# A change to a kernel

A Trainium2 kernel in Tile for eight cores. Each change is traced through the code before it is run; then its result is given, and at the end why.

## The inputs

From the reference program:

~~~python
kernel_name = 'mk_xattn_ffn_d1_seqx_r4_282c24'
~~~

The reference program's inputs, by name, type and shape, before any split over the cores:

~~~text
x: bfloat16 [32, 256, 256]
ctx_1024: bfloat16 [32, 120, 256]
L0_xattn_Wq: bfloat16 [256, 256]
L0_xattn_Wk: bfloat16 [256, 256]
L0_xattn_Wv: bfloat16 [256, 256]
L0_xattn_Wp: bfloat16 [256, 256]
L0_xattn_bp: bfloat16 [256]
L0_ffn_norm_weight: bfloat16 [256]
L0_ffn_router_weight: bfloat16 [16, 256]
L0_ffn_router_bias: bfloat16 [16]
L0_ffn_fc1_weight: bfloat16 [16, 1024, 256]
L0_ffn_fc1_bias: bfloat16 [16, 1024]
L0_ffn_fc2_weight: bfloat16 [16, 256, 1024]
L0_ffn_fc2_bias: bfloat16 [16, 256]
~~~

## The kernel

This version passes the check below. Parts that the changes do not touch are left out, as marked.

~~~python
import numpy as np
import ml_dtypes
import concourse.replica_groups as rgs
from concourse import mybir, bass
from concourse.libnrt import PhysicalAddress
AF = mybir.ActivationFunctionType
ALU = mybir.AluOpType
AX = mybir.AxisListType
BF = mybir.dt.bfloat16
F32 = mybir.dt.float32
F16 = mybir.dt.float16
I32 = mybir.dt.int32
U32 = mybir.dt.uint32
CORES = ("core_a", "core_b", "hbm")
GROUP = [list(range(8))]
SCALE = 0.25
EPS = 1e-5
SAFE = 75.0
LIST = 128
ROW = 272
YROW = 260
NROUNDS = 6
FIRST = (0.02, 0.05, 0.075, 0.095, 0.115, 0.14, 0.2)
NT = 7
NDV = 4
EDGES = (-1.0,) + FIRST + (1.0,)
def const_tables():
# ... lines 28 to 47 left out
    late = {
# ... lines 49 to 68 left out
        "ubase": (f32([-128.0 * u for u in range(8)]), F32),
        "pw8": (f32([8.0 ** (1 - q) for q in range(NROUNDS + 1)]), F32),
    }
    return early, late
def input_shard_spec():
    return {
        "x": (CORES, None, None),
        "ctx_1024": (CORES, None, None),
        "L0_ffn_fc1_weight": (CORES, None, None),
        "L0_ffn_fc1_bias": (CORES, None),
        "L0_ffn_fc2_weight": (CORES, None, None),
        "L0_ffn_fc2_bias": (CORES, None),
    }
def kernel(tc, ins, outs):
    nc = tc.nc
    V, S, G, T = nc.vector, nc.scalar, nc.gpsimd, nc.tensor
# ... lines 85 to 87 left out
    zrows = nc.dram_tensor("zrows", [8, 128, 8, ROW], BF)
    ydr = [nc.dram_tensor(f"ydr{e}", [4097, YROW], BF) for e in range(2)]
    with nc.allow_low_precision(reason="counts up to 128 are exact in bf16"), tc.sbuf_pool(name="sb", bufs=1) as sb, tc.sbuf_pool(name="wk", bufs=2) as wk, \
            tc.psum_pool(name="ps", bufs=1) as pp:
        def m_ps(shape, dt=F32, name="m", tag=None):
            return pp.tile(shape, dt, name=name, tag="m", bufs=3)
        def s_ps(name="s"):
            return pp.tile([128, 2, 512], F32, name=name, tag="s", bufs=2)
        const = {}
        def load_consts(table, name):
# ... lines 98 to 107 left out
            t = sb.tile([128, at], F32, name=name)
            nc.sync.dma_start(out=t[:], in_=src[:])
            for k, (o, n, dt) in spans.items():
                v = t[:, o:o + n]
                const[k] = v if dt == F32 else v.bitcast(dt)
        early, late = const_tables()
        xt = sb.tile([128, 4, 2, 256], BF, name="xt")
        wq = sb.tile([128, 2, 256], BF, name="wq")
        wk_ = sb.tile([128, 2, 256], BF, name="wk_")
        wv = sb.tile([128, 2, 256], BF, name="wv")
        wpx = sb.tile([128, 2, 288], BF, name="wpx")
        ctx = sb.tile([120, 4, 256], BF, name="ctx")
        small = sb.tile([18, 256], BF, name="small")
# ... lines 121 to 135 left out
        bpx = sb.tile([1, 288], BF, name="bpx")
        nc.sync.dma_start(out=bpx[:, 0:256], in_=ins["L0_xattn_bp"].rearrange("(o d) -> o d", o=1))
        rb = sb.tile([1, 16], BF, name="rb")
        nc.sync.dma_start(out=rb[:], in_=ins["L0_ffn_router_bias"].rearrange("(o d) -> o d", o=1))
        wn = sb.tile([128, 4, 2048], BF, name="wn", tag="wnsel")
        w1n = [wn[:, e].rearrange("p (c d) -> p c d", c=8) for e in range(2)]
        w2n = [wn[:, 2 + e].rearrange("p (c f) -> p c f", c=2) for e in range(2)]
        b1 = sb.tile([128, 2, 8], BF, name="b1")
        b1f = sb.tile([128, 2, 8], F32, name="b1f")
        b2b = sb.tile([128, 2, 256], BF, name="b2b")
# ... lines 146 to 149 left out
        fin = sb.tile([128, 8, 8, 256], BF, name="fin")
        nc.sync.dma_start(out=b2b[:], in_=ins["L0_ffn_fc2_bias"].rearrange("(o e) d -> o e d", o=1).to_broadcast([128, 2, 256]))
        pidc = sb.tile([128, 1], F32, name="pidc")
# ... lines 153 to 155 left out
        onesb = sb.tile([128, 128], BF, name="onesb")
        V.memset(onesb[:], 1.0)
        warm = sb.tile([128, 1], F32, name="warm")
        S.activation(out=warm[:], in_=onesb[:, 0:1], func=AF.Exp)
        ET = mybir.EngineType
        busy = sb.tile([128, 512], BF, name="busy")
        V.memset(busy[:], 0.0)
        wmt = pp.tile([128, 512], F32, name="wmt", tag="wm", bufs=1)
        def pe_busy(n):
            for _ in range(n):
                T.matmul(wmt[:], lhsT=onesb[:], rhs=busy[:], start=True, stop=True)
        ctxT = [sb.tile([128, 4, 120], BF, name=f"ctxT{c}") for c in range(2)]
        kT = [[[sb.tile([128, 240], BF, name=f"kT{o}{a}{q}") for q in range(2)] for a in range(2)] for o in range(2)]
        wqc = sb.tile([128, 2, 256], BF, name="wqc")
        st1 = [sb.tile([128, 2, 6], F32, name=f"st1{b}") for b in range(4)]
        mv1 = [sb.tile([128, 2, 2], F32, name=f"mv1{b}") for b in range(4)]
        veps = [sb.tile([128, 2], F32, name=f"veps{b}") for b in range(4)]
        rstd = [sb.tile([128, 2], F32, name=f"rstd{b}") for b in range(4)]
        rsh = [sb.tile([128, 2, 2], BF, name=f"rsh{b}") for b in range(4)]
        xT = [sb.tile([128, 2, 256], BF, name=f"xT{b}") for b in range(4)]
        qT = [sb.tile([128, 2, 256], BF, name=f"qT{b}") for b in range(4)]
        vz = [sb.tile([120, 16, 17], BF, name=f"vz{b}") for b in range(4)]
        pb = [None] * 4
        held = {}
        late_acts = []
        deferring = [False]
        def act(fn):
            if deferring[0]:
                late_acts.append(fn)
            else:
                fn()
        def flush_acts():
            for fn in late_acts:
                fn()
            late_acts.clear()
        def split(dst_hi, dst_lo, src):
            V.tensor_copy(dst_hi, src)
            V.tensor_tensor(out=dst_lo, in0=src, in1=dst_hi, op=ALU.subtract)
        def stage_bn(b):
            for h in range(2):
                V.bn_stats(out=st1[b][:, h, :], in_=xt[:, b, h, :])
            for h in range(2):
                V.bn_aggr(out=mv1[b][:, h, :], in_=st1[b][:, h, :])
            V.tensor_scalar(out=veps[b][:], in0=mv1[b][:, :, 1], scalar1=EPS, scalar2=None, op0=ALU.add)
            G.tensor_tensor(out=rstd[b][:], in0=veps[b][:], in1=mhalf[:, 0:2], op=ALU.pow)
        def stage_xt(b):
            tp = m_ps([128, 2, 256], BF, "xtp")
            for kc in range(2):
                for h in range(2):
                    T.transpose(tp[:, kc, h * 128:(h + 1) * 128], xt[:, b, h, kc * 128:(kc + 1) * 128], ident)
            act(lambda: S.copy(xT[b][:], tp[:]))
        def stage_rsh(b):
            split(rsh[b][:, 0], rsh[b][:, 1], rstd[b][:])
        def stage_rb(b):
            rp = m_ps([128, 256], F32, "rp")
            for h in range(2):
                for a in range(2):
                    T.matmul(rp[:, h * 128:(h + 1) * 128], lhsT=rsh[b][:, a, h:h + 1].to_broadcast([128, 128]), rhs=ident, start=(a == 0), stop=(a == 1))
            rB = wk.tile([128, 256], F32, name="rB", tag="rB")
            act(lambda: S.copy(rB[:], rp[:]))
            held["rB", b] = rB
        def stage_q(b):
            qp = m_ps([128, 2, 256], F32, "qp")
            for oc in range(2):
                for kc in range(2):
                    T.matmul(qp[:, oc], lhsT=wqc[:, kc, oc * 128:(oc + 1) * 128], rhs=xT[b][:, kc], start=(kc == 0), stop=(kc == 1))
            held["qp", b] = qp
        def stage_qm(b):
            V.tensor_tensor(out=qT[b][:], in0=held["qp", b][:], in1=held["rB", b][:].unsqueeze(1).to_broadcast([128, 2, 256]), op=ALU.mult)
        def stage_v(b):
            vp = m_ps([120, 256], F32, "vp")
            for kc in range(2):
                T.matmul(vp[:], lhsT=ctxT[kc][:, b, :], rhs=wv[:, kc], start=(kc == 0), stop=(kc == 1))
            act(lambda: S.copy(vz[b][:, :, 0:16], vp[:].rearrange("p (h d) -> p h d", d=16)))
        smT = sb.tile([128, 2, 18], F32, name="smT")
        wr = sb.tile([128, 2, 16], F32, name="wr")
        wrb = sb.tile([128, 2, 2, 16], BF, name="wrb")
        wc = sb.tile([128, 2, 16], F32, name="wc")
        sq = sb.tile([128, 2, 16], F32, name="wsq")
        rs = sb.tile([128, 16], F32, name="rs")
        Rsq = sb.tile([128, 1], F32, name="Rsq")
        Re = sb.tile([128, 1], F32, name="Re")
        wpT = sb.tile([128, 2, 256], BF, name="wpT")
        rbb = sb.tile([128, 16], F32, name="rbb")
        bpT = sb.tile([128, 2], BF, name="bpT")
        pws = sb.tile([128, 2, 16], F32, name="pws")
        bws = sb.tile([1, 16], F32, name="bws")
        def stage_router(k):
# ... lines 244 to 265 left out
            elif k == 3:
# ... lines 267 to 283 left out
                split(bpx[:, 256:272], bpx[:, 272:288], bws[:])
            else:
                rt = m_ps([128, 128], F32, "rt4")
                for c in range(2):
                    T.matmul(rt[:, 48:64], lhsT=onesf, rhs=sq[:, c], start=(c == 0), stop=(c == 1))
                T.matmul(rt[:, 112:128], lhsT=onesb[0:1, :], rhs=rb[:], start=True, stop=True)
                V.tensor_scalar(out=rs[:], in0=rt[:, 48:64], scalar1=16.2 * 16.2, scalar2=1e-12, op0=ALU.mult, op1=ALU.add)
                V.tensor_copy(rbb[:], rt[:, 112:128])
# ... lines 292 to 295 left out
        rsum = [sb.tile([128, 16], F32, name=f"rsum{t}") for t in range(8)]
        OT = [sb.tile([128, 2, 128], BF, name=f"OT{t}") for t in range(8)]
        x1 = sb.tile([128, 8, 256], F32, name="x1")
        st2 = sb.tile([128, 8, 6], F32, name="st2")
        mv2 = [sb.tile([128, 2], F32, name=f"mv2{t}") for t in range(8)]
        u2 = [sb.tile([128, 2], F32, name=f"u2{b}") for b in range(4)]
        s2 = sb.tile([128, 8], F32, name="s2")
        rl = [sb.tile([128, 2, 16], F32, name=f"rl{b}") for b in range(4)]
        lge = sb.tile([128, 16, 8], F32, name="lge")
        x1r = sb.tile([128, 8, 256], F32, name="x1r")
        rows = sb.tile([128, 8, ROW], BF, name="rows")
        qkm = sb.tile([128, 2, 2], F32, name="qkm")
        qa = sb.tile([128, 2], F32, name="qa")
        qsq = sb.tile([128, 2, 1024], BF, name="qsq", tag="selq")
        ksq = sb.tile([128, 2, 480], BF, name="ksq", tag="gtk")
        def stage_ksq():
            for oc in range(2):
                for q in range(2):
                    G.tensor_tensor(out=ksq[:, oc, 240 * q:240 * q + 240], in0=kT[oc][0][q][:], in1=kT[oc][1][q][:], op=ALU.add)
                G.tensor_tensor(out=ksq[:, oc], in0=ksq[:, oc], in1=ksq[:, oc], op=ALU.mult)
        def stage_sq(b, eng=G):
            eng.tensor_tensor(out=qsq[:, :, b * 256:(b + 1) * 256], in0=qT[b][:], in1=qT[b][:], op=ALU.mult)
        def stage_bound(w, oc):
            src = ksq if w else qsq
            V.tensor_scalar(out=src[:, oc], in0=src[:, oc], scalar1=1.0, scalar2=0.0, op0=ALU.mult, op1=ALU.max, accum_out=qkm[:, w, oc:oc + 1])
        def stage_safe():
            G.tensor_tensor(out=qa[:], in0=qkm[:, 0], in1=qkm[:, 1], op=ALU.mult)
            G.tensor_tensor(out=qa[:], in0=qa[:], in1=const["phalf"].to_broadcast([128, 2]), op=ALU.pow)
        def stage_safe2():
            hs = sb.tile([128, 2, 8], F32, name="hs")
            V.tensor_tensor(out=hs[:], in0=const["hsel"].unsqueeze(1).to_broadcast([128, 2, 8]), in1=qa[:].unsqueeze(2).to_broadcast([128, 2, 8]), op=ALU.mult)
            held["hs"] = hs
        def stage_safe3():
            hs = held["hs"]
            hp_ = pp.tile([1, 16], F32, name="hsp", tag="s", bufs=2)
            T.matmul(hp_[:], lhsT=onesf[:, 0:1], rhs=hs[:].rearrange("p o h -> p (o h)"), start=True, stop=True)
            hb = sb.tile([1, 1], F32, name="hb")
            V.tensor_reduce(out=hb[:], in_=hp_[:], axis=AX.X, op=ALU.max)
            safe = sb.tile([1, 1], I32, name="safe")
            V.tensor_scalar(out=safe[:], in0=hb[:], scalar1=SAFE / SCALE, scalar2=None, op0=ALU.is_le)
            return safe
        def stage_p_max(t):
            b = t // 2
            h2 = t % 2
            Pq = wk.tile([128, 16, 120], BF, name="Pq", tag="big")
            mr = wk.tile([128, 16], F32, name="mr")
            for oc in range(2):
                for hf in range(2):
                    h0 = oc * 8 + hf * 4
                    sp = s_ps("spq")
                    for par in range(2):
                        for ii in range(2):
                            r0 = 32 * (2 * hf + ii)
                            T.matmul(sp[:, ii, par * 120:(par + 1) * 120], lhsT=qT[b][r0:r0 + 32, oc, h2 * 128:(h2 + 1) * 128], rhs=kT[oc][par][b // 2][r0:r0 + 32, b % 2 * 120:b % 2 * 120 + 120], start=True, stop=True)
                    sv_ = sp[:, :, 0:240].rearrange("p a (c s) -> p a c s", c=2)
                    m4 = mr[:, h0:h0 + 4].rearrange("p (a c) -> p a c", c=2)
                    V.tensor_reduce(out=m4, in_=sv_, axis=AX.X, op=ALU.max)
                    Sx = wk.tile([128, 2, 2, 120], F32, name="Sx", tag="rB")
                    V.tensor_tensor(out=Sx[:], in0=sv_, in1=m4.unsqueeze(3).to_broadcast([128, 2, 2, 120]), op=ALU.subtract)
                    S.activation(out=Pq[:, h0:h0 + 4, :], in_=Sx[:].rearrange("p a c s -> p (a c) s"), func=AF.Exp, scale=SCALE)
            P = wk.tile([120, 16, 128], BF, name="Pm", tag="big")
            for hf in range(2):
                pt = pp.tile([120, 8, 128], BF, name="pmt", tag="s", bufs=2)
# ... lines 359 to 363 left out
        def stage_s(k):
            b, oc, hf = k // 4, k // 2 % 2, k % 2
            sp = s_ps("sp")
            sps[k] = sp
            for par in range(2):
                for ii in range(2):
                    r0 = 32 * (2 * hf + ii)
                    T.matmul(sp[0:120, ii, par * 256:(par + 1) * 256], lhsT=kT[oc][par][b // 2][r0:r0 + 32, b % 2 * 120:b % 2 * 120 + 120], rhs=qT[b][r0:r0 + 32, oc], start=True, stop=True)
        def stage_e(k):
            b = k // 4
            if k % 4 == 0:
                pb[b] = wk.tile([120, 16, 256], BF, name="P", tag="big")
            S.activation(out=pb[b][:, 4 * (k % 4):4 * (k % 4) + 4, :], in_=sps[k][0:120].rearrange("p a (c q) -> p (a c) q", c=2), func=AF.Exp, scale=SCALE)
        def stage_o(t, P, h2, tail=False):
            op = pp.tile([128, 16, 17], F32, name="opt", tag="s", bufs=2) if tail else m_ps([128, 16, 17], F32, "op")
            for h in range(16):
                T.matmul(op[:, h, :], lhsT=P[:, h, h2 * 128:(h2 + 1) * 128], rhs=vz[t // 2][:, h, :], start=True, stop=True)
            On = wk.tile([128, 16, 16], BF, name="On")
            V.reciprocal(rsum[t][:], op[:, :, 16])
            V.tensor_tensor(out=On[:], in0=op[:, :, 0:16], in1=rsum[t][:].unsqueeze(2).to_broadcast([128, 16, 16]), op=ALU.mult)
            held["On", t] = On
        def stage_ot(t, tag="m", bufs=3):
            ot = pp.tile([128, 2, 128], BF, name="otp" + tag, tag=tag, bufs=bufs)
            for c in range(2):
                T.transpose(ot[:, c, :], held["On", t][:, c * 8:(c + 1) * 8, :].rearrange("p h d -> p (h d)"), ident)
            act(lambda: S.copy(OT[t][:], ot[:]))
        def stage_x1(t, h):
            stage_xp(t, h)
            stage_xd(t, h)
        def stage_xp(t, h, res=False):
            xp = m_ps([128, 288], F32, "xp")
            b = t // 2
            held["xp", t] = xp
            for c in range(2):
                T.matmul(xp[:], lhsT=OT[t][:, c, :], rhs=wpx[:, c], start=(c == 0), stop=False)
            for c in range(2):
                T.matmul(xp[:, 256:288], lhsT=xT[b][:, c, h * 128:(h + 1) * 128], rhs=wrb[:, c].rearrange("p a e -> p (a e)"), start=False, stop=False)
            if res:
                T.matmul(xp[:, 0:256], lhsT=ident, rhs=xt[:, b, h], start=False, stop=False)
            T.matmul(xp[:], lhsT=onesb[0:1, :], rhs=bpx[:], start=False, stop=True)
        def stage_xd(t, h, res=False):
            b = t // 2
            xp = held["xp", t]
            if res:
                V.bn_stats(out=st2[:, t, :], in_=xp[:, 0:256])
            else:
                V.tensor_tensor(out=x1[:, t, :], in0=xp[:, 0:256], in1=xt[:, b, h], op=ALU.add)
                V.bn_stats(out=st2[:, t, :], in_=x1[:, t, :])
            V.tensor_reduce(out=rl[b][:, h, :], in_=xp[:, 256:288].rearrange("p (a e) -> p e a", a=2), axis=AX.X, op=ALU.add)
            if res:
                late_acts.append(lambda: S.copy(x1[:, t, :], xp[:, 0:256]))
            V.bn_aggr(out=mv2[t][:], in_=st2[:, t, :])
            V.tensor_scalar(out=u2[b][:, h:h + 1], in0=mv2[t][:, 1:2], scalar1=EPS * EPS / (1.0 + EPS), scalar2=None, op0=ALU.add)
        def stage_s2(b):
            G.tensor_tensor(out=s2[:, 2 * b:2 * b + 2], in0=u2[b][:], in1=mhalf[:, 0:2], op=ALU.pow)
        def stage_rows(t, eng):
            eng.tensor_scalar(out=rows[:, t, 0:256], in0=x1[:, t, :], scalar1=mv2[t][:, 0:1], scalar2=s2[:, t:t + 1], op0=ALU.subtract, op1=ALU.mult)
        lb = sb.tile([128, 8, 16], F32, name="lb")
        mx = sb.tile([128, 8], F32, name="mx")
        pe = sb.tile([128, 8, 16], F32, name="pe")
        sm = sb.tile([128, 8], F32, name="sm")
        rs_ = sb.tile([128, 8], F32, name="rs_")
        def stage_prob(b0, n):
            ts = slice(2 * b0, 2 * b0 + 2 * n)
            m = 2 * n
            for b in range(b0, b0 + n):
                V.tensor_tensor(out=lb[:, 2 * b:2 * b + 2], in0=rl[b][:], in1=s2[:, 2 * b:2 * b + 2].unsqueeze(2).to_broadcast([128, 2, 16]), op=ALU.mult)
            V.tensor_tensor(out=lb[:, ts], in0=lb[:, ts], in1=rbb[:].unsqueeze(1).to_broadcast([128, m, 16]), op=ALU.add)
            V.tensor_reduce(out=mx[:, ts], in_=lb[:, ts], axis=AX.X, op=ALU.max)
            V.tensor_tensor(out=lb[:, ts], in0=lb[:, ts], in1=mx[:, ts].unsqueeze(2).to_broadcast([128, m, 16]), op=ALU.subtract)
            S.activation(out=pe[:, ts], in_=lb[:, ts], func=AF.Exp)
            V.tensor_reduce(out=sm[:, ts], in_=pe[:, ts], axis=AX.X, op=ALU.add)
            V.reciprocal(rs_[:, ts], sm[:, ts])
            V.tensor_tensor(out=rows[:, ts, 256:272], in0=pe[:, ts], in1=rs_[:, ts].unsqueeze(2).to_broadcast([128, m, 16]), op=ALU.mult)
        def stage_rot(b, eng):
            for g in range(4):
                u0 = 2 * (b ^ g)
                gsl = slice(32 * g, 32 * g + 32)
                eng.tensor_tensor(out=lge[gsl, :, u0:u0 + 2], in0=rl[b][gsl].rearrange("p t e -> p e t"), in1=s2[gsl, 2 * b:2 * b + 2].unsqueeze(1).to_broadcast([32, 16, 2]), op=ALU.mult)
        V.tensor_copy(b1f[:], b1[:])
        w1T = [sb.tile([128, 2, 8, 128], BF, name=f"w1T{e}") for e in range(2)]
        w2T = [sb.tile([128, 8, 256], BF, name=f"w2T{e}") for e in range(2)]
        def stage_wp(e, q, tail=False):
            if q < 2:
                tp = pp.tile([128, 8, 128], BF, name="w1tq", tag="wm", bufs=1) if tail else pp.tile([128, 16, 128], BF, name="w1tp", tag="s", bufs=2)
                for fc in range(8):
                    T.transpose(tp[:, fc, :], w1n[e][:, fc, q * 128:(q + 1) * 128], ident)
            else:
                w2v = w2n[e].rearrange("p c (f k) -> p c k f", k=8)
                tp = pp.tile([128, 8, 256], BF, name="w2tp", tag="s", bufs=2)
                for f4 in range(4):
                    for dc in range(2):
                        T.transpose(tp[:, f4, dc * 128:(dc + 1) * 128], w2v[:, dc, (q - 2) * 4 + f4, :], ident)
            held["w", e, q] = tp
        def stage_we(e, q, js=(0, 1)):
            tp = held["w", e, q]
            for j in js:
                if q < 2:
                    S.activation(out=w1T[e][:, q, 4 * j:4 * j + 4], in_=tp[:, 4 * j:4 * j + 4], func=AF.Copy, scale=smT[:, q, 16:17])
                else:
                    f0 = (q - 2) * 4 + 2 * j
                    S.copy(w2T[e][:, f0:f0 + 2, :], tp[:, 2 * j:2 * j + 2])
        lgs = sb.tile([128, 128], F32, name="lgs")
        def stage_lgt():
            lgt = m_ps([128, 128], F32, "lgt")
            T.transpose(lgt[:], lge[:].rearrange("p e t -> p (e t)"), identf)
            V.tensor_copy(lgs[:], lgt[:])
        for b in range(4):
            G.memset(vz[b][:, :, 16:17], 1.0)
        with tc.manual_schedule(engines={ET.PE, ET.Activation, ET.DVE, ET.Pool}):
            pe_busy(7)
            tp = [m_ps([128, 4, 120], BF, f"ctxp{c}") for c in range(2)]
            for c in range(2):
                for b in range(4):
                    T.transpose(tp[c][:, b, :], ctx[:, b, c * 128:(c + 1) * 128], ident[0:120, 0:120])
            stage_bn(0)
            S.copy(ctxT[1][:], tp[1][:])
            stage_xt(0)
            V.tensor_copy(ctxT[0][:], tp[0][:])
            cm = m_ps([128, 256], F32, "cm")
            for kc in range(2):
                T.matmul(cm[:], lhsT=onesb[:], rhs=wq[:, kc], start=(kc == 0), stop=(kc == 1))
            for kc in range(2):
                V.scalar_tensor_tensor(out=wqc[:, kc], in0=cm[:], scalar=-1.0 / 256, in1=wq[:, kc], op0=ALU.mult, op1=ALU.add)
            stage_rsh(0)
            pe_busy(1)
            def stage_kp(oc, q):
                kp = m_ps([128, 240], F32, "kp")
                for kc in range(2):
                    T.matmul(kp[:], lhsT=wk_[:, kc, oc * 128:(oc + 1) * 128], rhs=ctxT[kc][:, 2 * q:2 * q + 2].rearrange("p b s -> p (b s)"), start=(kc == 0), stop=(kc == 1))
                V.tensor_scalar(out=kT[oc][0][q][:], in0=kp[:], scalar1=meo[:, 0:1], scalar2=None, op0=ALU.mult)
                act(lambda: S.activation(out=kT[oc][1][q][:], in_=kp[:], func=AF.Copy, scale=meo[:, 1:2]))
            stage_kp(0, 0)
            pe_busy(1)
            stage_rb(0)
            stage_q(0)
            stage_qm(0)
            pe_busy(3)
            stage_s(0)
            stage_s(1)
            for k in range(16):
                b, i = divmod(k, 4)
                a = b - 1
                stage_e(k)
                flush_acts()
                deferring[0] = 0 < k < 15
                if i == 0:
                    if b < 2:
                        stage_bn(b + 1 if b == 0 else 3)
                    if b == 0:
                        stage_kp(1, 0)
                        stage_xt(1)
                    else:
                        if b < 3:
                            stage_q(b + 1)
                        stage_o(2 * a, pb[a], 0)
                    if b == 1:
                        stage_router(3)
                elif i == 1:
                    if b == 0:
                        stage_rsh(1)
                        stage_rb(1)
                        stage_q(1)
                        stage_router(0)
                    else:
                        if b < 3:
                            stage_qm(b + 1)
# ... lines 531 to 533 left out
                        stage_v(b)
                        stage_ot(2 * a, "wm", 1)
                        if b == 1:
                            stage_kp(0, 1)
                        elif b == 2:
                            stage_rot(0, V)
                elif i == 2:
                    if b == 0:
                        stage_qm(1)
                        stage_bn(2)
                        stage_v(0)
                        stage_router(1)
                    else:
                        if b == 1:
                            stage_rsh(3)
                        stage_ot(2 * a + 1, "wm", 1)
                        stage_xp(2 * a, 0, b == 3)
                        stage_xd(2 * a, 0, b == 3)
                        if b == 2:
                            stage_sq(3, V)
                        if b == 1:
                            stage_kp(1, 1)
                            stage_router(4)
                else:
                    if b == 0:
                        stage_rsh(2)
                    if b < 2:
                        stage_xt(b + 2)
                        stage_rb(b + 2)
                    if b == 0:
                        stage_router(2)
                    else:
                        if b < 3:
                            stage_x1(2 * a + 1, 1)
                            stage_s2(a)
                    if b == 1:
                        stage_ksq()
                        stage_sq(0)
                        stage_sq(1)
                if k == 12:
                    stage_bound(1, 0)
                    stage_bound(1, 1)
                if k == 13:
                    stage_bound(0, 0)
                    stage_bound(0, 1)
                    stage_safe()
                    stage_rows(0, G)
                    stage_rows(1, G)
                if k < 4:
                    pe_busy(2)
                if k < 14:
                    stage_s(k + 2)
            deferring[0] = False
            stage_o(6, pb[3], 0, True)
            stage_o(7, pb[3], 1, True)
            stage_xp(5, 1, True)
            stage_ot(6)
            stage_xd(5, 1, True)
            stage_s2(2)
            stage_ot(7, "s", 2)
            flush_acts()
            stage_rot(1, V)
            stage_safe2()
            stage_xp(6, 0, True)
            stage_xd(6, 0, True)
            stage_rows(2, G)
            safe_t = stage_safe3()
            stage_xp(7, 1, True)
            flush_acts()
            stage_xd(7, 1, True)
            stage_s2(3)
            flush_acts()
            stage_wp(0, 0, True)
            stage_we(0, 0)
            stage_wp(0, 1)
            stage_we(0, 1)
            stage_rot(2, V)
            stage_rot(3, V)
            stage_lgt()
            stage_wp(0, 2)
            stage_we(0, 2)
            stage_wp(0, 3)
        safe = nc.values_load(safe_t[:], engines=[ET.PE, ET.Activation, ET.DVE, ET.Pool], min_val=0, max_val=1)
        with tc.If(safe == 0, preferred_fallthrough_block=True):
            for t in range(8):
                stage_o(t, stage_p_max(t), 0)
                stage_ot(t)
                stage_x1(t, t % 2)
                if t % 2:
                    stage_s2(t // 2)
                    stage_rot(t // 2, V)
            stage_lgt()
            for t in range(3):
                stage_rows(t, V)
        bdp, bdn, tri, iopos, cu = (const[k] for k in ("bdp", "bdn", "tri", "iopos", "cu"))
        k7, thr, scol, scolh, em, tri16, sh16, rcol, posc = (const[k] for k in ("k7", "thr", "scol", "scolh", "em", "tri16", "sh16", "rcol", "posc"))
        sv = const["sv"].rearrange("p (g q) -> p g q", g=4)
        tri16, sh16, em, rcol = tri16[0:16], sh16[0:16], em[0:16], rcol[0:16]
        T1 = sb.tile([128, NT], F32, name="T1")
        V.tensor_scalar(out=T1[:], in0=const["ftab"], scalar1=Re[:], scalar2=None, op0=ALU.mult)
        dfR = sb.tile([128, NT + 1], F32, name="dfR")
        dwR = sb.tile([128, NT + 1], F32, name="dwR")
        V.tensor_scalar(out=dfR[:], in0=const["dfirst"], scalar1=Re[:], scalar2=None, op0=ALU.mult)
        V.tensor_scalar(out=dwR[:], in0=const["dwid"], scalar1=Re[:], scalar2=None, op0=ALU.mult)
        ge1 = sb.tile([128, NT + 1], F32, name="ge1")
        V.memset(ge1[:], 1.0)
        nullr = sb.tile([1, YROW], BF, name="nullr")
        V.memset(nullr[:], 0.0)
        V.memset(nullr[:, 258:260].bitcast(F32), -1.0)
        for e in range(2):
            nc.sync.dma_start(out=ydr[e][4096:4097, :], in_=nullr[:])
        L = sb.tile([128, 128], F32, name="L")
        SN = sb.tile([16, 16], F32, name="SN")
        yv = [ydr[e][0:4096, :].rearrange("(r p g) f -> p r (g f)", r=8, g=4) for e in range(2)]
        with tc.collective(replica_groups=GROUP, shared_outs=[L[:], zrows[:], SN[:], ydr[0][:], ydr[1][:], fin[:]], sems=11) as cc:
            i0 = cc.remote_dma_broadcast_einops(L[:], lgs[:], remote_sem=cc.sems[0], rearrange="R (S e t) f -> S (e R t) f", sizes={"e": 2, "t": 8})
            for t in range(3, 6):
                stage_rows(t, G)
            stage_rows(6, G)
            stage_rows(7, G)
            stage_prob(0, 4)
            stage_we(0, 3)
            zr = zrows[:].rearrange("r p t f -> p r (t f)")
            i1 = cc.remote_dma_broadcast_einops(zr, rows[:].rearrange("p t f -> p (t f)"), remote_sem=cc.sems[1], repeat="R p f -> S p R f")
            for g in range(4):
                gsl = slice(32 * g, 32 * g + 32)
                if g == 0:
                    nc.sync.dma_start(out=x1r[gsl], in_=x1[gsl])
                else:
                    for v in range(4):
                        w = v ^ g
                        nc.sync.dma_start(out=x1r[gsl, 2 * v:2 * v + 2], in_=x1[gsl, 2 * w:2 * w + 2])
            cc.wait_inc(cc.sems[0], i0, acquire=[L[:]])
            lo = sb.tile([128, 1], F32, name="lo")
            Tt = T1
            st1 = sb.tile([128, 1], F32, name="stw")
            st = sb.tile([128, NROUNDS + 1], F32, name="st")
            with tc.manual_schedule(engines={ET.PE, ET.Activation}):
                for r in range(NROUNDS):
                    cnt = wk.tile([128, NT], BF, name="cnt")
                    for k in range(NT):
                        junk = wk.tile([128, 128], BF, name=f"junk{k}")
                        if k < NDV:
                            V.tensor_scalar(out=junk[:], in0=L[:], scalar1=Tt[:, k:k + 1], scalar2=0.0, op0=ALU.is_ge, op1=ALU.add, accum_out=cnt[:, k:k + 1])
                        else:
                            S.activation(out=junk[:], in_=L[:], func=AF.Sign, bias=Tt[:, k:k + 1], scale=-1.0, accum_out=cnt[:, k:k + 1])
                    if r > 0:
                        stage_we(1, (r - 1) // 2, ((r - 1) % 2,))
                    tot = m_ps([128, NT], F32, "tot")
                    T.matmul(tot[:, 0:NDV], lhsT=bdp, rhs=cnt[:, 0:NDV], start=True, stop=True)
                    T.matmul(tot[:, NDV:NT], lhsT=bdn, rhs=cnt[:, NDV:NT], start=True, stop=True)
                    if r % 2 == 0 or r == NROUNDS - 1:
                        stage_wp(1, (r + 1) // 2)
                    ge = wk.tile([128, NT], F32, name="ge")
                    nge = wk.tile([128, 1], F32, name="nge")
                    if r == 0:
                        jk = wk.tile([128, NT + 1], F32, name="jk")
                        jk2 = wk.tile([128, NT + 1], F32, name="jk2")
                        V.tensor_tensor(out=ge1[:, 0:NT], in0=tot[:], in1=thr, op=ALU.is_ge)
                        V.scalar_tensor_tensor(out=jk2[:], in0=ge1[:], scalar=1.0, in1=dwR[:], op0=ALU.mult, op1=ALU.mult, accum_out=st1[:])
                        V.scalar_tensor_tensor(out=jk[:], in0=ge1[:], scalar=1.0, in1=dfR[:], op0=ALU.mult, op1=ALU.mult, accum_out=lo[:])
                        Tt = wk.tile([128, NT], F32, name="Tt")
                        V.tensor_scalar(out=Tt[:], in0=k7, scalar1=st1[:], scalar2=lo[:], op0=ALU.mult, op1=ALU.add)
                        V.tensor_scalar(out=st[:], in0=const["pw8"], scalar1=st1[:], scalar2=None, op0=ALU.mult)
                    else:
                        V.scalar_tensor_tensor(out=ge[:], in0=tot[:], scalar=1.0, in1=thr, op0=ALU.mult, op1=ALU.is_ge, accum_out=nge[:])
                        if r + 1 < NROUNDS:
                            Tt = wk.tile([128, NT], F32, name="Tt")
                            V.scalar_tensor_tensor(out=Tt[:], in0=st[:, r:r + 1].to_broadcast([128, NT]), scalar=nge[:], in1=Ta[:], op0=ALU.mult, op1=ALU.add)
                        lo2 = wk.tile([128, 1], F32, name="lo2")
                        V.scalar_tensor_tensor(out=lo2[:], in0=nge[:], scalar=st[:, r:r + 1], in1=lo[:], op0=ALU.mult, op1=ALU.add)
                        lo = lo2
                    if r + 2 < NROUNDS:
                        Ta = wk.tile([128, NT], F32, name="Ta")
                        V.tensor_scalar(out=Ta[:], in0=k7, scalar1=st[:, r + 2:r + 3], scalar2=lo[:], op0=ALU.mult, op1=ALU.add)
                for j in range(5, 8):
                    stage_we(1, j // 2, (j % 2,))
            M = sb.tile([128, 128], F32, name="M")
            nb_ = sb.tile([128, 1], BF, name="nb_")
            C = sb.tile([128, 128], F32, name="C")
            Bx = sb.tile([128, 3], F32, name="Bx")
            C16 = sb.tile([128, 128], F16, name="C16")
            oh1 = sb.tile([128, 4, 128], F16, name="oh1")
            oh2 = sb.tile([128, 4, 128], F16, name="oh2")
            v_i = sb.tile([128, 2, 4], I32, name="v_i")
            w_i = sb.tile([128, 2, 4], I32, name="w_i")
            rowi = [sb.tile([128, 4], I32, name=f"rowi{e}") for e in range(2)]
            idxf = sb.tile([128, 2, 4], F32, name="idxf")
            ct = sb.tile([128, 2, 4, 2], F32, name="ct")
            ctu = sb.tile([128, 2, 2], F32, name="ctu")
            cti = sb.tile([128, 2, 4], I32, name="cti")
            bxs = sb.tile([1, 16, 2, 8], F32, name="bxs")
            accs = [[sb.tile([128, 2], F32, name=f"acc{e}{o}") for o in range(2)] for e in range(2)]
            gt = sb.tile([128, 2, 4, ROW], BF, name="gt", tag="gtk")
            zflat = zrows[:].rearrange("r p t f -> (r p t) f")
            gps = {}
            def k_pe(e):
                es = slice(64 * e, 64 * e + 64)
                for o in (1, 0):
                    gp = m_ps([128, 2, 128], F32, "gp") if e == 0 else pp.tile([128, 2, 128], F32, name="gps", tag="s", bufs=2)
                    gps[e, o] = gp
                    for k in range(2):
                        g = 2 * k + o
                        T.matmul(gp[:, k, :], lhsT=oh2[es, g, :], rhs=C16[es, :], start=True, stop=False)
                        T.matmul(gp[:, k, :], lhsT=oh1[es, g, :], rhs=C16[es, :], start=False, stop=True)
                ctp = m_ps([128, 4, 2], F32, "ctp")
                gps[e, 2] = ctp
                for g in range(4):
                    T.matmul(ctp[:, g, :], lhsT=oh2[es, g, :], rhs=cu[es, 0:2], start=True, stop=False)
                    T.matmul(ctp[:, g, :], lhsT=oh1[es, g, :], rhs=cu[es, 0:2], start=False, stop=True)
            def k_acc(e):
                for k in range(2):
                    g = 2 * k + 1
                    junk = wk.tile([128, 128], BF, name=f"jc{g}")
                    S.activation(out=junk[:], in_=gps[e, 1][:, k, :], func=AF.Sign, bias=scolh[:, g:g + 1], scale=-1.0, accum_out=accs[e][1][:, k:k + 1])
                for k in range(2):
                    g = 2 * k
                    junk = wk.tile([128, 128], BF, name=f"jc{g}")
                    V.tensor_scalar(out=junk[:], in0=gps[e, 0][:, k, :], scalar1=scol[:, g:g + 1], scalar2=0.0, op0=ALU.is_le, op1=ALU.add, accum_out=accs[e][0][:, k:k + 1])
            def k_row(e):
                V.tensor_copy(ct[:, e], gps[e, 2][:])
                V.tensor_scalar(out=ctu[:, e], in0=ct[:, e, 1::2, 1], scalar1=512.0, scalar2=None, op0=ALU.add)
                V.scalar_tensor_tensor(out=v_i[:, e, 0::2], in0=accs[e][0][:], scalar=8.0, in1=ct[:, e, 0::2, 1], op0=ALU.mult, op1=ALU.add)
                V.scalar_tensor_tensor(out=v_i[:, e, 1::2], in0=accs[e][1][:], scalar=4.0, in1=ctu[:, e, :], op0=ALU.mult, op1=ALU.add)
                V.tensor_copy(cti[:, e], ct[:, e, :, 0])
                V.tensor_scalar(out=w_i[:, e], in0=v_i[:, e], scalar1=7, scalar2=6, op0=ALU.logical_shift_right, op1=ALU.bitwise_and)
                V.tensor_tensor(out=w_i[:, e], in0=w_i[:, e], in1=v_i[:, e], op=ALU.bitwise_xor)
                V.tensor_tensor(out=rowi[e][:], in0=w_i[:, e], in1=cti[:, e], op=ALU.add)
            def k_idx(e):
                V.tensor_copy(idxf[:, e, 0::2], accs[e][0][:])
                V.tensor_scalar(out=idxf[:, e, 1::2], in0=accs[e][1][:], scalar1=0.5, scalar2=64.0, op0=ALU.mult, op1=ALU.add)
                V.scalar_tensor_tensor(out=idxf[:, e], in0=ct[:, e, :, 1], scalar=128.0, in1=idxf[:, e], op0=ALU.mult, op1=ALU.add)
                V.tensor_tensor(out=idxf[:, e], in0=ct[:, e, :, 0], in1=idxf[:, e], op=ALU.add)
            with tc.manual_schedule(engines={ET.PE, ET.Activation, ET.DVE}):
                V.tensor_scalar(out=M[:], in0=L[:], scalar1=lo[:], scalar2=0.0, op0=ALU.is_ge, op1=ALU.add, accum_out=nb_[:])
                bxp = m_ps([128, 1], F32, "bxp")
                T.matmul(bxp[:], lhsT=tri, rhs=nb_[:], start=True, stop=True)
                V.tensor_tensor_scan(out=C[:], data0=M[:], data1=M[:], initial=0.0, op0=ALU.add, op1=ALU.bypass)
                V.tensor_copy(Bx[:, 2:3], nb_[:])
                V.tensor_copy(Bx[:, 0:1], bxp[:])
                V.tensor_tensor(out=Bx[:, 1:2], in0=Bx[:, 0:1], in1=nb_[:], op=ALU.add)
                V.tensor_scalar(out=oh2[:], in0=sv, scalar1=Bx[:, 0:1], scalar2=None, op0=ALU.is_ge)
                V.tensor_scalar(out=C16[:], in0=C[:], scalar1=Bx[:, 0:1], scalar2=2047.0, op0=ALU.add, op1=ALU.min)
                V.tensor_scalar(out=oh1[:], in0=sv, scalar1=Bx[:, 1:2], scalar2=-1.0, op0=ALU.is_ge, op1=ALU.mult)
                bxt = pp.tile([1, 2, 128], F32, name="bxt", tag="s", bufs=2)
                T.transpose(bxt[:, 0, :], Bx[:, 0:1], identf)
                T.transpose(bxt[:, 1, :], Bx[:, 2:3], identf)
                k_pe(0)
                V.tensor_copy(bxs[:].rearrange("o a v u -> o v a u"), bxt[:].rearrange("o v (a u) -> o v a u", u=8))
# ... lines 783 to 797 left out
            lri = sb.tile([128, 8, 2], I32, name="lri")
            cs = sb.tile([16, 8], F32, name="cs")
            dl = sb.tile([16, 8, 2], F32, name="dl")
            dlh = sb.tile([16, 8, 2, 2], BF, name="dlh")
            base = sb.tile([16, 8], F32, name="base")
            nm = sb.tile([16, 8, 2], F32, name="nm")
            H = sb.tile([16, 8, 128], BF, name="H")
            tot2 = sb.tile([128, 8, 2], F32, name="tot2")
            vld = sb.tile([128, 8, 2], F32, name="vld")
            lr = sb.tile([128, 8, 2], F32, name="lr")
            over = sb.tile([1, 1], I32, name="over")
            ov = sb.tile([1, 1], F32, name="ov")
            def list_pe(k, lp):
                if k == 0:
                    T.matmul(lp[0:16, 0:8], lhsT=tri16, rhs=SN[:, 8:16], start=True, stop=True)
                elif k == 1:
                    T.matmul(lp[0:16, 8:16], lhsT=sh16, rhs=base[:], start=True, stop=True)
                elif k == 2:
                    T.matmul(lp[:, 16:32], lhsT=onesf[0:16, :], rhs=nm[:].rearrange("p u e -> p (u e)"), start=True, stop=True)
                else:
                    for u in range(8):
                        T.matmul(lp[:, 32 + 4 * u:36 + 4 * u], lhsT=H[:, u, :], rhs=dlh[:, u].rearrange("p a e -> p (a e)"), start=True, stop=True)
            def list_dve(k, lp):
                if k == 0:
# ... lines 822 to 830 left out
                elif k == 2:
# ... lines 832 to 834 left out
                    V.tensor_scalar(out=over[:], in0=ov[:], scalar1=float(LIST), scalar2=None, op0=ALU.is_gt)
                else:
                    V.tensor_reduce(out=lr[:], in_=lp[:, 32:64].rearrange("p (u a e) -> p u e a", a=2, e=2), axis=AX.X, op=ALU.add)
                    V.scalar_tensor_tensor(out=lr[:], in0=lr[:], scalar=posc[:, 1:2], in1=vld[:], op0=ALU.add, op1=ALU.mult)
                    V.tensor_scalar(out=lri[:], in0=lr[:], scalar1=4096.0, scalar2=None, op0=ALU.add)
            ub = sb.tile([128, 8], F32, name="ub")
            V.tensor_scalar(out=ub[:], in0=const["ubase"], scalar1=pidc[:], scalar2=None, op0=ALU.subtract)
            def stage_long():
# ... lines 843 to 848 left out
                cps.append(pp.tile([128, 512], F32, name="cplw", tag="wm", bufs=1)[:, 0:257])
                for e in range(2):
                    yl = ydr[e][0:4096, :].rearrange("(q p k) f -> q p k f", q=4, k=8)
                    for q in range(4):
                        big = wk.tile([128, 8, YROW], BF, name="ylong", tag="big")
                        nc.sync.dma_start(out=big[:], in_=yl[q])
                        for k in range(8):
                            sl = wk.tile([128, 8, 128], BF, name="slong", tag="xe")
# ... lines 857 to 859 left out
                for u in range(8):
                    g1 = wk.tile([128, 1], F32, name="g1")
# ... lines 862 to 867 left out
            ysb = [sb.tile([128, 4, YROW], BF, name=f"ysb{e}") for e in range(2)]
            gate = sb.tile([128, 2, 4], F32, name="gate")
            gb = sb.tile([128, 2, 4, 256], F32, name="gb")
# ... lines 871 to 874 left out
            def f_dummy(n):
                for k in range(n):
                    T.matmul(wm[:], lhsT=C16[:], rhs=oh1[:].rearrange("p g q -> p (g q)"), start=True, stop=True)
            def f_xe(e, g, tp):
                for dc in range(2):
                    T.transpose(tp[:, g, dc, :], gt[:, e, g, dc * 128:(dc + 1) * 128], ident)
                V.tensor_copy(xes[e][:, :, g * 128:(g + 1) * 128], tp[:, g])
            def f_xe1(tp):
                for g in range(4):
                    for dc in range(2):
                        T.transpose(tp[:, g, dc, :], gt[:, 1, g, dc * 128:(dc + 1) * 128], ident)
                xv = xes[1][:].rearrange("p c (g q) -> p g c q", g=4)
                for k in range(2):
                    V.tensor_copy(xv[:, 2 * k:2 * k + 2], tp[:, 2 * k:2 * k + 2])
            def f_xtile(e):
                xes[e] = wk.tile([128, 2, 512], BF, name="xe", tag="xe")
                return pp.tile([128, 4, 2, 128], BF, name="xetp", tag="m", bufs=3) if e == 0 else pp.tile([128, 4, 2, 128], BF, name="xetq", tag="wm", bufs=1)
            def f_gate(e):
                V.tensor_copy(gate[:, e], gt[:, e, :, bass.ds(pid * 2 + (256 + e), 1)].rearrange("p g o -> p (g o)"))
                V.tensor_copy(ysb[e][:, :, 256], gate[:, e])
                for g in range(4):
                    V.tensor_scalar(out=gb[:, e, g, :], in0=b2b[:, e], scalar1=gate[:, e, g:g + 1], scalar2=None, op0=ALU.mult)
                V.tensor_copy(ysb[e][:, :, 258:260].bitcast(F32).rearrange("p g o -> p (g o)"), idxf[:, e])
            def f_h(e, k, q):
                if k == 0 and q == 0:
                    hTs[e] = wk.tile([128, 2, 8, 256], BF, name="hT", tag="big")
                hp = pp.tile([128, 4, 256], F32, name="hp", tag="s", bufs=2)
                for c in range(4):
                    for dc in range(2):
                        T.matmul(hp[:, c, :], lhsT=w1T[e][:, dc, 4 * q + c, :], rhs=xes[e][:, dc, 256 * k:256 * k + 256], start=(dc == 0), stop=(dc == 1))
                for c in range(4):
                    fc = 4 * q + c
                    S.activation(out=hTs[e][:, k, fc, :], in_=hp[:, c, :], func=AF.Gelu, bias=b1f[:, e, fc:fc + 1], scale=1.0)
            def f_y(e, k, fcs):
                if fcs[0] == 0:
                    yps[e][k] = m_ps([128, 2, 256], F32, f"yp{e}{k}")
                for fc in fcs:
                    for g in range(2):
                        T.matmul(yps[e][k][:, g, :], lhsT=hTs[e][:, k, fc, g * 128:(g + 1) * 128], rhs=w2T[e][:, fc, :], start=(fc == 0 and g == 0), stop=(fc == 7 and g == 1))
            def f_out(e, k):
                for g in (2 * k, 2 * k + 1):
                    V.scalar_tensor_tensor(out=ysb[e][:, g, 0:256], in0=yps[e][k][:, g % 2, :], scalar=gate[:, e, g:g + 1], in1=gb[:, e, g, :], op0=ALU.mult, op1=ALU.add)
            def f_send(e, k):
                w = slice(2 * YROW * k, 2 * YROW * k + 2 * YROW)
                incs.append(cc.remote_dma_broadcast_einops(yv[e][:, :, w], ysb[e][:, 2 * k:2 * k + 2].rearrange("p g f -> p (g f)"), remote_sem=cc.sems[3 + e], repeat="R p f -> S p R f"))
            with tc.manual_schedule(engines={mybir.EngineType.PE, mybir.EngineType.DVE, mybir.EngineType.Activation}):
                wm = pp.tile([128, 512], F32, name="wm2", tag="wm", bufs=1)
# ... lines 922 to 962 left out
            win = sb.tile([128, 2, 8, YROW], BF, name="win")
            Sel = sb.tile([128, 2, 8, 128], BF, name="Sel", tag="selq")
            def gather(e, u):
                G.indirect_dma_start(out=win[:, e, u, :], out_offset=None, in_=ydr[e][:, :], in_offset=bass.IndirectOffsetOnAxis(ap=lri[:, u, e:e + 1].bitcast(U32), axis=0))
            gs = sb.tile([128, 8], F32, name="gs")
            rg_ = sb.tile([128, 8], F32, name="rg_")
            def sel(e, u):
                V.tensor_scalar(out=Sel[:, e, u, :], in0=iopos, scalar1=win[:, e, u, 258:260].bitcast(F32), scalar2=ub[:, u:u + 1], op0=ALU.subtract, op1=ALU.is_equal)
            cps_ = [None] * 8
            def c_sel(u):
                cps_[u] = m_ps([128, 257], F32, "cp")
                sel(1, u)
                for e in range(2):
                    T.matmul(cps_[u][:], lhsT=Sel[:, e, u, :], rhs=win[:, e, u, 0:257], start=(e == 0), stop=(e == 1))
            def c_rcp(u):
                V.tensor_scalar(out=gs[:, u:u + 1], in0=cps_[u][:, 256:257], scalar1=1e-38, scalar2=None, op0=ALU.max)
                V.reciprocal(rg_[:, u:u + 1], gs[:, u:u + 1])
            def c_out(u):
                V.scalar_tensor_tensor(out=fin[:, 0, u, :], in0=cps_[u][:, 0:256], scalar=rg_[:, u:u + 1], in1=x1r[:, u, :], op0=ALU.mult, op1=ALU.add)
            def stage_c(u):
                if u == 0:
                    c_sel(0)
                c_rcp(u)
                if u < 7:
                    c_sel(u + 1)
                c_out(u)
            ov = out.rearrange("(r b) (p h) d -> p b r (h d)", b=4, h=2)
            CH = ((0, 1), (1, 2), (2, 3), (3, 4), (4, 6), (6, 8))
            def arms(v):
                for arm in tc.SwitchCoreId([mybir.EngineType.Pool], n=128):
# ... lines 993 to 995 left out
                    if rank != 0:
                        if v < len(CH):
                            us = slice(*CH[v])
                            pa = PhysicalAddress.from_phys(phys)
                            cc.remote_dma(fin[:, rank, us, :], fin[:, 0, us, :], remote_sem=cc.sems[5 + v], pid=pa.pnc, routing_id=pa.rid, dma_engine_mask=rgs.get_dma_mask_from_physical(arm.pa.phys, phys))
                    else:
                        if v == 0:
                            cc.wait_entry_barrier(synchronizes=[fin[:]])
                        else:
                            us = slice(*CH[v - 1])
                            n = sum(bin(rgs.get_dma_mask_from_physical(rgs.logical_to_physical_core_id(b0 + k), arm.pa.phys)).count("1") for k in range(1, 8))
                            cc.wait_inc(cc.sems[4 + v], n, acquire=[fin[:, :, us, :]])
            def store(v):
                u0, u1 = CH[v]
                for g in range(4):
                    dst = ov[32 * g:32 * g + 32, (u0 // 2) ^ g]
                    if u1 - u0 == 1:
                        dst = dst[:, :, (u0 % 2) * 256:(u0 % 2) * 256 + 256]
                    nc.sync.dma_start(out=dst, in_=fin[32 * g:32 * g + 32, :, u0:u1, :].rearrange("p r h d -> p r (h d)"))
# ... lines 1015 to 1042 left out
~~~

## The check

Each version is built for the chip and then run in the instruction-level simulator with its race detector on. The run must end, and the outputs must be finite and agree with the reference within bounds. A version can fail by a data race, a semaphore race, a deadlock, NaN or inf, wrong values, a read of memory that it has not written, or a refusal by the build. The simulator fills memory that was never written with NaN and refuses most reads of bytes that still belong to an earlier tile. Tile gives a tile its slot at its first write; tiles of one tag take their slots in the order in which the code first writes them, while other ready work may be reordered; a deadlock over slots is found when the kernel is built.

## Change 1, to the kernel above

~~~diff
--- before.py
+++ after.py
@@ -651,8 +651,8 @@
                 stage_rows(t, G)
             stage_rows(6, G)
             stage_rows(7, G)
+            stage_we(0, 3, (0,))
             stage_prob(0, 4)
-            stage_we(0, 3)
             zr = zrows[:].rearrange("r p t f -> p r (t f)")
             i1 = cc.remote_dma_broadcast_einops(zr, rows[:].rearrange("p t f -> p (t f)"), remote_sem=cc.sems[1], repeat="R p f -> S p R f")
             for g in range(4):
@@ -677,13 +677,15 @@
                             V.tensor_scalar(out=junk[:], in0=L[:], scalar1=Tt[:, k:k + 1], scalar2=0.0, op0=ALU.is_ge, op1=ALU.add, accum_out=cnt[:, k:k + 1])
                         else:
                             S.activation(out=junk[:], in_=L[:], func=AF.Sign, bias=Tt[:, k:k + 1], scale=-1.0, accum_out=cnt[:, k:k + 1])
-                    if r > 0:
-                        stage_we(1, (r - 1) // 2, ((r - 1) % 2,))
+                    if r == 0:
+                        stage_we(0, 3, (1,))
+                    if r > 1:
+                        stage_we(1, (r - 2) // 2, ((r - 2) % 2,))
                     tot = m_ps([128, NT], F32, "tot")
                     T.matmul(tot[:, 0:NDV], lhsT=bdp, rhs=cnt[:, 0:NDV], start=True, stop=True)
                     T.matmul(tot[:, NDV:NT], lhsT=bdn, rhs=cnt[:, NDV:NT], start=True, stop=True)
-                    if r % 2 == 0 or r == NROUNDS - 1:
-                        stage_wp(1, (r + 1) // 2)
+                    if r in (1, 2, 4, 5):
+                        stage_wp(1, (1, 2, 4, 5).index(r))
                     ge = wk.tile([128, NT], F32, name="ge")
                     nge = wk.tile([128, 1], F32, name="nge")
                     if r == 0:
@@ -706,7 +708,7 @@
                     if r + 2 < NROUNDS:
                         Ta = wk.tile([128, NT], F32, name="Ta")
                         V.tensor_scalar(out=Ta[:], in0=k7, scalar1=st[:, r + 2:r + 3], scalar2=lo[:], op0=ALU.mult, op1=ALU.add)
-                for j in range(5, 8):
+                for j in range(4, 8):
                     stage_we(1, j // 2, (j % 2,))
             M = sb.tile([128, 128], F32, name="M")
             nb_ = sb.tile([128, 1], BF, name="nb_")
~~~

### Trace

1. The diff, hunk by hunk.
 - Hunk 1: `stage_we(0, 3)` becomes `stage_we(0, 3, (0,))` and moves ahead of `stage_prob(0, 4)`. It reads the PSUM tile `w2tp` of `held["w", 0, 3]` (tag "s", bufs 2) and writes `w2T[0]`.
 - Hunk 2a: round 0 gains `stage_we(0, 3, (1,))`; from `r > 1` the call is `stage_we(1, (r - 2) // 2, ((r - 2) % 2,))`. ACT, tag "s", `w2T[0]` and `w1T[1]`.
 - Hunk 2b: `stage_wp(1, ...)` runs in rounds 1, 2, 4, 5 with q from `.index(r)`. PE, tag "s".
 - Hunk 3: the tail loop begins at 4 instead of 5. ACT, `w2T[1]`.

2. Coverage of expert 0, q = 3. `f0 = (q - 2) * 4 + 2 * j` gives 4 for j = 0 and 6 for j = 1, so the halves write `w2T[0][:, 4:6]` and `[:, 6:8]` from `tp[:, 0:2]` and `tp[:, 2:4]`. `stage_wp(0, 3)` filled `tp[:, f4, ...]` for f4 = 0..3, each of 256 columns, before the `tc.If`. Both halves read written bytes, and together they equal the old single call. The dictionary key `("w", 0, 3)` is not overwritten by later calls, which use e = 1.

3. Coverage of expert 1, run by hand.
 - r = 0: `we(0,3,1)`; no `wp`.
 - r = 1: no `we`; `wp(1,0)`.
 - r = 2: `we(1,0,0)`; `wp(1,1)`.
 - r = 3: `we(1,0,1)`.
 - r = 4: `we(1,1,0)`; `wp(1,2)`.
 - r = 5: `we(1,1,1)`; `wp(1,3)`.
 - Tail j = 4, 5, 6, 7: `we(1,2,0)`, `we(1,2,1)`, `we(1,3,0)`, `we(1,3,1)`.

 All eight halves appear once. Does any `we` come before its `wp`? `we(1,0,0)` sits in round 2 after the `wp` of round 1; `we(1,1,0)` in round 4 after round 2; q = 2 and q = 3 are read only in the tail, after rounds 4 and 5. The lookup `held["w", e, q]` therefore finds its key each time, and `(1, 2, 4, 5).index(r)` yields 0, 1, 2, 3 with no missing value.

4. Slots of tag "s". The printed first writes around here, apart from those in the `tc.If` body, are `wp(0,2)`, `wp(0,3)`, then `wp(1,0)` to `wp(1,3)`. Call the slots X for `wp(0,2)` and Y for `wp(0,3)`. Can the later release of `wp(0,3)` block PE for ever?
 - `wp(1,0)` in round 1: X was freed by `stage_we(0, 2)` long before.
 - `wp(1,1)` in round 2: needs Y, whose last reader is `we(0,3,1)`, on ACT in round 0 right after the three Sign activations. Those need only `L`, `T1` and free `cnt`/`junk` slots. No PE work of round 2 is needed.
 - `wp(1,2)` in round 4: needs X, last read by `we(1,0,1)` on ACT in round 3.
 - `wp(1,3)` in round 5: needs Y, last read by `we(1,1,1)`, in the same round. This is the tightest spot and gets its own step.

5. Round 5 as a possible cycle. ACT order: three Signs, then `we(1,1,1)`. PE order: the two `tot` matmuls, then `wp(1,3)`. The Signs need `Tt` from round 4, which DVE makes from `tot` of round 4 and which PE issued before `wp(1,2)`. `we(1,1,1)` needs `wp(1,1)`, done in round 2. Then PE waits on ACT, and ACT waits on nothing that PE has yet to issue. In the code the reader stands above `stage_wp`, so the release is also recorded before the new tile's first write. No cycle.

6. Round 4 the same way: PE issues `tot`, then `wp(1,2)`, which waits for ACT's round 3. ACT in round 4 needs `Tt` from `tot` of round 3, and PE issued that earlier. Round 3 has no `wp`, so nothing holds it.

7. The slots behind the rounds. `bxt` and later `gps` for e = 1 use tag "s". `bxt` can take X after `we(1,2,1)`, and the next takes Y after `we(1,3,1)`. Both readers stand in the ACT list of the preceding schedule and depend only on `wp` calls already issued on PE. PE then waits on ACT with ACT free to proceed; `k_acc(0)` and its Sign on the m-tag tiles comes later in the ACT list.

8. The `tc.If` arm. `stage_p_max` takes "s" tiles while Y may be held by `wp(0,3)`. Its readers stood after the `If` before the change and still do, so in that arm X alone serves `spq` and `pmt` one after another: each `spq` is consumed by the reduce and subtract before the next. The number of pinned slots has not changed there.

9. PSUM banks. A `w2tp` tile is 8 x 256 x 2 = 4096 bytes, two banks; the four written blocks are 2048 bytes, one bank. The Trainium skill's PSUM page makes two engines on one bank and quadrant a hardware error. Does PE write a bank while ACT reads it? `wp(1,0)` in X can run beside `we(0,3,1)` only if that tile is in Y: different banks, since both are live. Reuse of Y waits for the release. DVE touches only `tot`, a different tag. Ordered.

10. Hunk 1 on ACT. `S.copy` now precedes the `Exp` in `stage_prob`. They share no tile: `w2T[0]` against `lb` and `pe`. Of the two, `stage_prob` alone feeds `rows` and hence `i1`, whose inputs are unchanged. The Exp/Sign/Copy mixture costs at most table loads.

11. Consumers. `f_y` reads `w2T[0][:, fc, :]` up to fc = 7 and `f_h` reads `w1T[1]`, both far past the tail loop, and the tiles' read-after-write tracking adds the semaphores. `wn` is read by PE one round later for q = 0; no printed writer of tag "wnsel" comes inside the rounds. Scale `smT[:, q, 16:17]` is indexed with q < 2 only.

12. Legality and space: no new tile, shape or operand form; ACT reading PSUM and writing SBUF is as in the full call.

13. Weighing. No fault was reached. The riskiest new access is `wp(1,3)` in round 5 reusing the slot of `wp(1,1)`, closed by `stage_we(1, (r - 2) // 2, ((r - 2) % 2,))` standing above it in that round with no dependence on later PE work. The forecast is that the check passes with the same values.

Verdict before the run: it passes the check (chance of passing: 93 in 100).

### Result

The version deadlocked.

~~~text
concourse.bass_interp.DeadlockException: Deadlock detected!
Tile spq_992 (needed by I-989, BassTileConditionalBlock from kernel.py::617) is waiting for a slot of tag 's' of pool 'ps' (bufs=2); only 1 of that tag's slots is held (by w2tp_966), but this control-flow block can't start until as many are free as its body uses.
If the tiles on a line above must be live at the same time, raise bufs= for their tag or give some of them another tag.
Core 0, ins I-1786, InstRemoteDMABroadcastHostgenTriggerAnt from kernel.py::649 deadlocked waiting for instruction I-1764, InstTensorCopy from kernel.py::470 to complete in instruction I-1786
Core 0, ins I-1787, InstTensorScalarPtr from kernel.py::420 deadlocked waiting for instruction I-1369, InstBNStatsAggregate from kernel.py::415 to complete in instruction I-1787
Core 0, ins I-1787, InstTensorScalarPtr from kernel.py::420 deadlocked waiting for instruction I-1366, InstTensorTensor from kernel.py::410 to complete in instruction I-1787
Core 0, ins I-1787, InstTensorScalarPtr from kernel.py::420 deadlocked waiting for instruction I-1371, InstTensorTensor from kernel.py::418 to complete in instruction I-1787
Core 0, ins I-1788, InstTensorScalarPtr from kernel.py::420 deadlocked waiting for instruction I-1564, InstTensorTensor from kernel.py::418 to complete in instruction I-1788
Core 0, ins I-1788, InstTensorScalarPtr from kernel.py::420 deadlocked waiting for instruction I-1465, InstTensorTensor from kernel.py::410 to complete in instruction I-1788
Core 0, ins I-1788, InstTensorScalarPtr from kernel.py::420 deadlocked waiting for instruction I-1468, InstBNStatsAggregate from kernel.py::415 to complete in instruction I-1788
Core 0, 
~~~

## Trying a fix

The message says that the conditional block I-989 of line 617, the `tc.If`, cannot start: its body needs both slots of tag "s" (`bufs=2`), and `w2tp_966` holds one. That is the tile of `stage_wp(0, 3)`, released after both halves are read. Before the change `stage_we(0, 3)` lay outside any manual schedule and could be taken ahead of the block. `stage_we(0, 3, (1,))` in round 0 is fixed behind three Signs on ACT. These read `L`, filled by the broadcast of line 649 (I-1786), which waits for the `lgs` copy of line 470 (I-1764), which is behind the block. That is a cycle; the round 0 line set it off. The remaining lines, cut after "Core 0,", are followers. The second half must be free to run before the block, so it goes directly after `stage_prob(0, 4)`.

~~~diff
--- before.py
+++ after.py
@@ -654,4 +654,5 @@
             stage_we(0, 3, (0,))
             stage_prob(0, 4)
+            stage_we(0, 3, (1,))
             zr = zrows[:].rearrange("r p t f -> p r (t f)")
             i1 = cc.remote_dma_broadcast_einops(zr, rows[:].rearrange("p t f -> p (t f)"), remote_sem=cc.sems[1], repeat="R p f -> S p R f")
@@ -678,6 +679,4 @@
                         else:
                             S.activation(out=junk[:], in_=L[:], func=AF.Sign, bias=Tt[:, k:k + 1], scale=-1.0, accum_out=cnt[:, k:k + 1])
-                    if r == 0:
-                        stage_we(0, 3, (1,))
                     if r > 1:
                         stage_we(1, (r - 2) // 2, ((r - 2) % 2,))
~~~

Both copies out of `w2tp_966` now need only the transposes and lie outside the manual schedule, so the tile can be released before the conditional block, as in the passing version. No tile or slot is added. The remaining risk is the shifted order of expert 1: `stage_wp(1, 3)` in round 5 waits for `stage_we(1, 1, 1)`, which stands above it and needs no later PE work. Each half is still copied once, so a pass is likely. Chance of passing: 93 in 100.

The patched version passed the check.

The pass bears out that the held slot stopped the build; the patched version was not run on a chip. The patch cures the fault and adds no order. It gives up the round 0 place of the second half of `stage_we(0, 3)`, but keeps the shifted rounds of expert 1. The first hunk, the early first half, was not tested alone. The `lgs` copy I-1764, which the try placed behind the block, belongs to the `stage_lgt()` inside it: its number lies between those of the block and of the broadcast. Another place to mend, untried, is `stage_wp(0, 3)`, moved behind the `tc.If`.

## Why change 1 failed

The rule comes from the message: a control-flow block starts only when as many slots of a tag are free as its body uses, not one after another as its tiles need them. In the passing kernel the `Exp` of `stage_prob(0, 4)`, which needs the block's outputs, stands above the last reader of the tile in the code, but no fixed order held the reader behind it, and the scheduler could take that reader first. An order fixed by `tc.manual_schedule` removes that freedom.

On a chip. The build stops while the instructions are being ordered, so no program exists and nothing reaches a chip.

The trace in hindsight. Step 8 met the place and closed it wrongly: "Its readers stood after the `If` before the change and still do, so in that arm X alone serves". It assumed that one free slot would do, and that a place after the `If` in the code means the same inside and outside `manual_schedule`.

Step 4 shares the fault: "Those need only `L`, `T1` and free `cnt`/`junk` slots" took `L` as given. Following it back through `cc.wait_inc(cc.sems[0], i0, acquire=[L[:]])` and `lgs[:]` leads to the `stage_lgt()` inside `tc.If`.

The block's two "s" names, `spq` and `pmt`, with `bufs=2`, are printed too. The rule that as many slots must be free first as the body uses is stated by the message alone. Steps 2 and 3, on the coverage of the halves, hold.

To carry over. When a reader of a pool tile that was filled before a `tc.If` is moved into a manually ordered engine list after it, trace what stands before it on that engine back to the block's outputs, and check whether the block's body needs the slot that the tile still holds.
